# A change to a kernel

A Trainium2 kernel in raw Bass. Each change is traced through the code before it is run; then its result is given, and at the end why.

## The inputs

The reference program's inputs, by name, type and shape:

~~~text
x: float32 [4, 512, 512]
ctx_2048: float32 [4, 64, 512]
mask_BxS2_ik0: int32 [4, 64]
mask_BxS2_bf1: bool [4, 64]
L0_xattn_ln1_scale: float32 [512]
L0_xattn_ln1_offset: float32 [512]
L0_xattn_wq1: float32 [512, 2048]
L0_xattn_bq1: float32 [2048]
L0_xattn_wk1: float32 [512, 2048]
L0_xattn_bk1: float32 [2048]
L0_xattn_wv1: float32 [512, 2048]
L0_xattn_bv1: float32 [2048]
L0_xattn_wo1: float32 [2048, 512]
L0_xattn_bo1: float32 [512]
L0_xattn_bias_k1: float32 [1, 1, 16, 128]
L0_xattn_bias_v1: float32 [1, 1, 16, 128]
L0_xattn_ln2_scale: float32 [512]
L0_xattn_ln2_offset: float32 [512]
L0_xattn_wq2: float32 [512, 2048]
L0_xattn_bq2: float32 [2048]
L0_xattn_wk2: float32 [512, 2048]
L0_xattn_bk2: float32 [2048]
L0_xattn_wv2: float32 [512, 2048]
L0_xattn_bv2: float32 [2048]
L0_xattn_wo2: float32 [2048, 512]
L0_xattn_bo2: float32 [512]
L0_xattn_bias_k2: float32 [1, 1, 16, 128]
L0_xattn_bias_v2: float32 [1, 1, 16, 128]
L0_xattn_ln_mlp_scale: float32 [512]
L0_xattn_ln_mlp_offset: float32 [512]
L0_xattn_w_fc1: float32 [512, 2048]
L0_xattn_b_fc1: float32 [2048]
L0_xattn_w_fc2: float32 [2048, 512]
L0_xattn_b_fc2: float32 [512]
L1_xattn_w_q: float32 [512, 512]
L1_xattn_w_k: float32 [512, 512]
L1_xattn_w_v: float32 [512, 512]
L1_xattn_w_o: float32 [512, 512]
L1_xattn_alpha: float32 []
L2_xattn_q_w: float32 [512, 512]
L2_xattn_q_b: float32 [512]
L2_xattn_kv_w: float32 [512, 1024]
L2_xattn_kv_b: float32 [1024]
L2_xattn_out_w: float32 [512, 512]
L2_xattn_out_b: float32 [512]
L2_xattn_postnorm_w: float32 [512]
L2_xattn_mlp_w1: float32 [512, 2048]
L2_xattn_mlp_b1: float32 [2048]
L2_xattn_mlp_w2: float32 [2048, 512]
L2_xattn_mlp_b2: float32 [512]
L3_xattn_ln1_w: float32 [512]
L3_xattn_ln1_b: float32 [512]
L3_xattn_q_w: float32 [512, 512]
L3_xattn_q_b: float32 [512]
L3_xattn_k_w: float32 [512, 512]
L3_xattn_k_b: float32 [512]
L3_xattn_v_w: float32 [512, 512]
L3_xattn_v_b: float32 [512]
L3_xattn_cproj_w: float32 [512, 512]
L3_xattn_cproj_b: float32 [512]
L3_xattn_ln2_w: float32 [512]
L3_xattn_ln2_b: float32 [512]
L3_xattn_fc_w: float32 [512, 2048]
L3_xattn_fc_b: float32 [2048]
L3_xattn_proj_w: float32 [2048, 512]
L3_xattn_proj_b: float32 [512]
~~~

## The kernel

This version passes the check below. Parts that the changes do not touch are left out, as marked.

~~~python
from contextlib import ExitStack
import concourse.bass as bass
from concourse import mybir
F32 = mybir.dt.float32
F32R = mybir.dt.float32r
I32 = mybir.dt.int32
U8 = mybir.dt.uint8
ALU = mybir.AluOpType
ACT = mybir.ActivationFunctionType
AX = mybir.AxisListType
P = 128
B = 4
S = 512
C = 64
D = 512
KT = D // P
TOK = B * S
TILES = TOK // P
TPB = S // P
CTOK = B * C
F = 2048
FB = F // D
# ... lines 23 to 55 left out
class Net:
    def __init__(self, nc, ctx, dram):
        self.nc, self.ctx, self.dram, self.stage_sems = nc, ctx, dram, []
        self.x = self.sbuf("x", [P, TILES, D], F32)
# ... lines 60 to 103 left out
def l0_attentions(n):
# ... lines 105 to 113 left out
    with ExitStack() as mem:
# ... lines 115 to 126 left out
        learnt_all = n.sbuf("l0_learnt_all", [P, TILES, HG, GROUPS], F32, mem)
# ... lines 128 to 234 left out
        def _(pe):
            def prep_bank(G, i):
                if i >= TPB:
                    pe.wait_ge(prep_out[i % TPB], prep_outs(G, i - TPB))
                elif G:
# ... lines 240 to 250 left out
            def map_values(G):
                pe.wait_ge(s["wo_loaded"], 16 * (G + 1))
                for pair in range(HG // 2):
                    pe.wait_ge(prep_out[(VALUE_TILE + 2 * pair) % TPB], prep_outs(G, VALUE_TILE + 2 * pair))
                    pe.wait_ge(prep_out[(VALUE_TILE + 2 * pair + 1) % TPB], prep_outs(G, VALUE_TILE + 2 * pair + 1))
                    for b in range(B):
                        out = prep_bank(G, OUT_TILE + B * pair + b)
                        for part in range(4):
                            h, at = 2 * pair + part // 2, b * C + part % 2 * 32
                            last = pe.matmul(out[32 * part:32 * part + 32, :], values[:, h, at:at + 32], wo[:, h, :], start=True, stop=True)
                        last.then_inc(s["prep_done"], 1)
# ... lines 262 to 356 left out
            for G in range(ALL):
# ... lines 358 to 362 left out
                map_values(G)
# ... lines 364 to 407 left out
        def _(act):
# ... lines 409 to 421 left out
            def take_values(G, heads):
                for h in heads:
                    act.activation(values[:, h, :], prep_bank(G, VALUE_TILE + h)[:, 0:CTOK], ACT.Identity,
                                   bias=kind(G, "bv", 1, h)).then_inc(prep_out[h % TPB], 1)
# ... lines 426 to 449 left out
            def exps(G, b):
                act.wait_ge(s["shifted"], G * B + b + 1)
                act.activation(soft[:, b % 2, :, :, :], soft[:, b % 2, :, :, :], ACT.Exp, scale=SCALE).then_inc(s["exped"], 1)
# ... lines 453 to 465 left out
            for G in range(ALL):
                a, first = G // GROUPS, G % GROUPS == 0
                if G == 0:
                    take_keys(G, range(HG))
                    take_values(G, (0,))
# ... lines 471 to 473 left out
                take_values(G, (1, 2, 3))
# ... lines 475 to 486 left out
                exps(G, 0)
# ... lines 488 to 491 left out
                exps(G, 1)
# ... lines 493 to 496 left out
                exps(G, 2)
                take_turned(G, 2)
                exps(G, 3)
# ... lines 500 to 502 left out
                if G + 1 < ALL:
                    take_keys(G + 1, (2, 3))
                    take_values(G + 1, (0,))
        @block.vector
        def _(dve):
# ... lines 508 to 523 left out
            def scale_rows(a, b):
# ... lines 525 to 530 left out
                for j in range(TPB):
                    last = dve.tensor_scalar(row_at(b, j), n.x[:, b * TPB + j, :], mean_var[:, b, j, 0:1], spread[:, b, j:j + 1],
                                             ALU.subtract, ALU.mult)
                last.then_inc(s["rows_ready"], 1)
            def take_map(G, tiles):
                for i in tiles:
                    pair, b = i // B, i % B
                    dve.wait_ge(s["map_high"], (QUERY_TILE - OUT_TILE) * G + i + 1)
                    dve.tensor_tensor(map_lo[:, pair, b, :], wide[:, i % TPB, :], map_hi[:, pair, b, :].bitcast(F32), ALU.subtract)\
# ... lines 540 to 550 left out
            def split_learnt(a):
# ... lines 552 to 554 left out
                link(dve.tensor_tensor(learnt_low[:, :], learnt_sum[:, :], learnt_map[:, :].bitcast(F32), ALU.subtract))
# ... lines 556 to 558 left out
            def shift(G, b, between=lambda step: None):
# ... lines 560 to 577 left out
                dve.tensor_tensor(whole, whole, top[:, b % 2, :].unsqueeze(2).to_broadcast([P, TPB * HG, K1]), ALU.subtract)\
                    .then_inc(s["shifted"], 1)
            def normalise(G, b):
# ... lines 581 to 594 left out
                if g == GROUPS - 1:
# ... lines 596 to 602 left out
                    dve.tensor_tensor(mine[:, :, :, LOW:LOW + GROUPS], here, mine[:, :, :, 0:GROUPS], ALU.subtract).then_inc(s["stack_ready"], 1)
            def split_probs(G, b):
                for pair in range(HG // 2):
                    use = USE["turn", G // GROUPS, G % GROUPS, b, pair]
                    dve.wait_ge(s["turned_high"], high_uses(G, b, pair))
                    dve.tensor_tensor(probs_lo[:, b % 2, pair, :], turned[:, use % 2, :], probs_hi[:, b % 2, pair, :].bitcast(F32),
                                      ALU.subtract).then_inc(turned_out[use % 2], 1)
            def add_outs(G, b, first, end):
                for j in range(first, end):
                    tile, t = TPB * (G * B + b) + j, b * TPB + j
                    dve.wait_ge(s["out_done"], tile + 1)
                    dve.tensor_tensor(n.x[:, t, :], added[:, t % 2, :], n.x[:, t, :], ALU.add).then_inc(s["out_added"], 1)
# ... lines 615 to 623 left out
            for G in range(ALL):
# ... lines 625 to 639 left out
                normalise(G, 0)
# ... lines 641 to 646 left out
                normalise(G, 1)
                add_outs(G, 0, 0, 2)
                split_probs(G, 1)
                shift(G, 2, lambda step: add_outs(G, 0, 2 + step, 3 + step))
                normalise(G, 2)
                add_outs(G, 1, 0, 2)
                split_probs(G, 2)
                shift(G, 3, lambda step: add_outs(G, 1, 2 + step, 3 + step))
                if last and G + 1 < ALL:
                    moments(a + 1, 0)
                add_outs(G, 2, 0, 2)
                normalise(G, 3)
                split_probs(G, 3)
                add_outs(G, 2, 2, TPB)
                if last and G + 1 < ALL:
                    moments(a + 1, 1)
                add_outs(G, 3, 0, TPB)
# ... lines 664 to 667 left out
def l1_attention(n, preload):
# ... lines 669 to 672 left out
    with ExitStack() as mem:
# ... lines 674 to 711 left out
        def _(pe):
# ... lines 713 to 720 left out
            def turn_x(b):
                for k in range(KT):
                    i = WIDE["x", b, k]
                    if i >= 4:
                        pe.wait_ge(wide_free[i % 4], i // 4)
                    for j in range(TPB):
                        last = pe.transpose(wide[:, i % 4, j * P:(j + 1) * P], n.x[:, b * TPB + j, k * P:(k + 1) * P], n.ident[:, :])
                    last.then_inc(s["wide_done"], 1)
# ... lines 729 to 735 left out
            def map_values(two):
                if two == 0:
                    pe.wait_ge(s["wo_loaded"], 16)
                    all_taken("value")
                out = work_bank(("value_map", two))
                for k in range(KT):
                    for e in range(2):
                        b = 2 * two + e
                        last = pe.matmul(out[e * C:(e + 1) * C, :], values[:, k, b * C:(b + 1) * C], wo[:, k, :], start=k == 0, stop=k == KT - 1)
                last.then_inc(s["work_done"], 1)
            def logits(b, j):
                if j == 0:
                    if b == 0:
                        all_taken("key_map")
                    for k in range(KT):
                        i = WIDE["x", b, k]
                        pe.wait_ge(wide_free[i % 4], i // 4 + 1)
                    if b >= 2:
                        pe.wait_ge(s["shifted"], b - 1)
                for k in range(KT):
                    last = pe.matmul(score[:, b % 2, j * C:(j + 1) * C], turned_x[:, b % 2, k, j * P:(j + 1) * P],
                                     key_map[:, k, b * C:(b + 1) * C], start=k == 0, stop=k == KT - 1)
                if j == TPB - 1:
                    last.then_inc(s["logits_done"], 1)
            def turn_probs(b):
                pe.wait_ge(s["probs_ready"], b + 1)
                if b >= 2:
                    pe.wait_ge(s["probs_taken"], b - 1)
                else:
                    pe.wait_ge(wide_free[b % 2], PER_BANK)
                for t in range(TPB):
                    last = pe.transpose(wide[:, b % 2, t * P:(t + 1) * P], probs[:, b % 2, t, :, :].rearrange("p two c -> p (two c)"), n.ident[:, :])
                last.then_inc(s["probs_turned"], 1)
            def out(b, t):
                if t == 0:
                    pe.wait_ge(s["probs_taken"], b + 1)
                    pe.wait_ge(map_copied[b], 16)
                use = b * TPB + t
                bank = 2 + use % 2
                if use < 2:
                    pe.wait_ge(wide_free[bank], PER_BANK)
                else:
                    pe.wait_ge(s["out_added"], use - 1)
                left = probs_T[:, b % 2, t * P:(t + 1) * P]
                pe.matmul(wide[:, bank, :], left, value_map[:, b, 0, :], start=True, stop=False)
                pe.matmul(wide[:, bank, :], left, value_map[:, b, 1, :], start=False, stop=True).then_inc(s["out_done"], 1)
            turn_x(0)
            turn_x(1)
            project("key", wk, "wk_loaded", n.ctx_f)
# ... lines 785 to 805 stand in the diff
            turn_probs(3)
            for t in range(TPB):
                out(3, t)
        @block.scalar
        def _(act):
            def take_work(kind, to):
                for m in range(KT):
                    use = (kind, m)
                    act.wait_ge(s["work_done"], WORK[use] + 1)
                    if kind == "value":
                        last = act.activation(to[:, m, :], work[:, WORK[use] % 2, 0:CTOK], ACT.Identity, scale=alpha[:, :])
                    else:
                        last = act.copy(to[:, m, :], work[:, WORK[use] % 2, 0:CTOK])
                    last.then_inc(work_free[WORK[use] % 2], 1)
            def take_x(b):
                for k in (0, 2):
                    i = WIDE["x", b, k]
                    act.wait_ge(s["wide_done"], i + 1)
                    if b >= 2:
                        act.wait_ge(s["logits_done"], b - 1)
                    act.copy(turned_x[:, b % 2, k, :], wide[:, i % 4, :]).then_inc(wide_free[i % 4], 1)
            def high_map(two):
                use = ("value_map", two)
                act.wait_ge(s["work_done"], WORK[use] + 1)
                for b in (2 * two, 2 * two + 1):
                    act.copy(value_map[half_of(b), b, 0, :], work[half_of(b), WORK[use] % 2, :]).then_inc(s["map_high"], 1)
            def exps(b):
                act.wait_ge(s["shifted"], b + 1)
                act.activation(soft[:, b % 2, :, :], soft[:, b % 2, :, :], ACT.Exp, scale=SCALE).then_inc(s["exped"], 1)
            def high_probs(b):
                act.wait_ge(s["probs_turned"], b + 1)
                if b >= 2:
                    act.wait_ge(s["out_done"], (b - 1) * TPB)
                act.copy(probs_T[:, b % 2, :], wide[:, b % 2, :]).then_inc(s["probs_high"], 1)
            act.wait_ge(s["alpha_loaded"], 16)
            take_x(0)
# ... lines 842 to 856 stand in the diff
        @block.vector
        def _(dve):
            links = [0]
            def link(instruction):
                links[0] += 1
                instruction.then_inc(s["chain"], 1)
                dve.wait_ge(s["chain"], links[0])
            def take_x(b):
                for k in (1, 3):
                    i = WIDE["x", b, k]
                    dve.wait_ge(s["wide_done"], i + 1)
                    if b >= 2:
                        dve.wait_ge(s["logits_done"], b - 1)
                    dve.tensor_copy(turned_x[:, b % 2, k, :], wide[:, i % 4, :]).then_inc(wide_free[i % 4], 1)
            def take_keys():
                for m in range(KT):
                    use = ("key", m)
                    dve.wait_ge(s["work_done"], WORK[use] + 1)
                    dve.tensor_copy(keys[:, m, :], work[:, WORK[use] % 2, 0:CTOK]).then_inc(work_free[WORK[use] % 2], 1)
            def low_map(two):
                use = ("value_map", two)
                for b in (2 * two, 2 * two + 1):
                    dve.wait_ge(s["map_high"], b + 1)
                    dve.tensor_tensor(value_map[half_of(b), b, 1, :], work[half_of(b), WORK[use] % 2, :],
                                      value_map[half_of(b), b, 0, :].bitcast(F32), ALU.subtract).then_inc(s["map_ready"], 1)
            def low_probs(b):
                dve.wait_ge(s["probs_high"], b + 1)
                low = slice(C, P)
                dve.tensor_tensor(probs_T[low, b % 2, :], wide[low, b % 2, :], probs_T[low, b % 2, :].bitcast(F32), ALU.subtract)\
                    .then_inc(s["probs_taken"], 1)
            def rows_max(b):
                u = b % 2
                dve.wait_ge(s["logits_done"], b + 1)
                link(dve.tensor_reduce(top[:, u, :], scores(b), AX.X, ALU.max))
                dve.tensor_tensor(soft[:, u, :, :], scores(b), top[:, u, :].unsqueeze(2).to_broadcast([P, TPB, C]), ALU.subtract)\
                    .then_inc(s["shifted"], 1)
            def scores(b):
                return score[:, b % 2, 0:TPB * C].rearrange("p (t c) -> p t c", t=TPB)
            def normalise(b):
                u = b % 2
                dve.wait_ge(s["exped"], b + 1)
                link(dve.tensor_reduce(total[:, u, :], soft[:, u, :, :], AX.X, ALU.add))
                link(dve.reciprocal(inverse[:, u, :], total[:, u, :]))
                if b >= 2:
# ... lines 901 to 931 stand in the diff
def l2_attention_stage(n, tag, weights, rows):
    nc = n.nc
    KEYS = S + C
    CHUNKS = S // P + 1
    GROUPS = H // 4
    ALL = B * GROUPS
    TILES_OF = 4 * TPB
    RING = 3
    ROW, LAST = 96, 99
    INV = 1.0 / HD
    with ExitStack() as mem:
        wq, wk, wv, wo = weights
        bq_scaled = n.sbuf(f"{tag}_bq_scaled", [P, 16], F32, mem)
        bv_row, bo_row = n.sbuf(f"{tag}_bv_row", [P, D], F32, mem), n.sbuf(f"{tag}_bo_row", [P, D], F32, mem)
        keep = n.sbuf(f"{tag}_keep", [1, CTOK], I32, mem)
        mask = n.sbuf(f"{tag}_mask", [1, CTOK], F32R, mem)
        ones = n.sbuf(f"{tag}_ones", [P, HD], F32, mem)
        source = n.sbuf(f"{tag}_source", [P, KT, KEYS], F32, mem)
        projected = n.sbuf(f"{tag}_projected", [P, 2, 2, KEYS], F32, mem)
        q_parts = n.sbuf(f"{tag}_q_parts", [P, 2, S], F32R, mem)
        k_parts = n.sbuf(f"{tag}_k_parts", [P, 2, KEYS], F32R, mem)
# ... lines 953 to 1031 left out
        def _(pool):
# ... lines 1033 to 1051 left out
            def split(g):
# ... lines 1053 to 1059 left out
                pool.tensor_tensor(q_parts[:, 1, :], q, q_parts[:, 0, :].bitcast(F32), ALU.subtract)
                pool.tensor_tensor(k_parts[:, 1, :], k, k_parts[:, 0, :].bitcast(F32), ALU.subtract).then_inc(s["parts_ready"], 1)
# ... lines 1062 to 1076 left out
        def _(pe):
# ... lines 1078 to 1155 left out
            def logits(g, i):
# ... lines 1157 to 1159 left out
                if i == 0:
# ... lines 1161 to 1163 left out
                    elif g % GROUPS == 1 and g > 1:
# ... lines 1165 to 1220 left out
            for i in range(TILES_OF):
                logits(0, i)
# ... lines 1223 to 1226 left out
            for g in range(ALL):
                for c in range(TPB):
                    for j in range(4):
                        logits_across(g, c, j)
                        if g + 1 < ALL:
                            logits(g + 1, TPB * c + j)
# ... lines 1233 to 1254 left out
        def _(act):
# ... lines 1256 to 1285 left out
            def exps(g, c):
                if CHUNKS * g + c >= RING:
                    act.wait_ge(s["mix_done"], CHUNKS * g + c - RING + 1)
                if c == 3 or c == 4:
                    act.wait_ge(s["pair_summed"], 2 * g + 1)
                elif g:
                    act.wait_ge(s["pair_summed"], 2 * g)
                for j in range(4):
                    use = across_use(g, c, j)
                    act.wait_ge(s["across_done"], use + 1)
                    act.activation(weighed[0:height(c), (CHUNKS * g + c) % RING, j, :], across[0:height(c), use % 2, :], ACT.Exp)\
                        .then_inc(s["across_read"], 1)
                    if turns(g) and c == 0:
                        take_next(g, j)
# ... lines 1300 to 1305 left out
            for g in range(ALL):
                for c in range(CHUNKS):
                    exps(g, c)
# ... lines 1309 to 1317 left out
        def _(dve):
# ... lines 1319 to 1321 left out
            def split(g):
# ... lines 1323 to 1330 left out
                dve.tensor_tensor(q_parts[:, 1, :], q, q_parts[:, 0, :].bitcast(F32), ALU.subtract)
                dve.tensor_tensor(k_parts[:, 1, :], k, k_parts[:, 0, :].bitcast(F32), ALU.subtract).then_inc(s["parts_ready"], 1)
            def take_values(b):
                for c in range(CHUNKS):
                    dve.wait_ge(s["values_done"], CHUNKS * b + c + 1)
                    dve.tensor_tensor(values[0:height(c), c, :], slot_bank[VALUE_BANK[c]][0:height(c), :], bv_row[0:height(c), :], ALU.add)\
                        .then_inc(s["values_out"], 1)
# ... lines 1338 to 1344 left out
            def split_tops(g):
# ... lines 1346 to 1353 left out
                dve.tensor_tensor(top_parts[:, :, :, 2], top[:, :, :], top_parts[:, :, :, 1], ALU.subtract).then_inc(s["top_split"], 1)
# ... lines 1355 to 1359 left out
            def normalise(g):
                m, b = g % GROUPS, g // GROUPS
                dve.wait_ge(s["inverse_ready"], 4 * (g + 1))
                if b and m == 0:
                    dve.wait_ge(s["out_done"], TPB * b)
                dve.tensor_tensor(mixed[:, m, :], gathered[:, :], inverse[:, :], ALU.mult).then_inc(s["mixed_ready"], 1)
            def add_out(b):
                dve.wait_ge(s["rows_ready"], TPB * (b + 1))
                for t in range(TPB):
                    dve.wait_ge(s["out_done"], TPB * b + t + 1)
                    dve.tensor_tensor(rows[:, t, :], slot_bank[OUT_BANK[t]], rows[:, t, :], ALU.add).then_inc(s["out_added"], 1)
            split(0)
            take_values(0)
# ... lines 1373 to 1376 left out
            for g in range(ALL):
                m, b = g % GROUPS, g // GROUPS
                late = g % GROUPS != 0
                for i in range(TILES_OF):
# ... lines 1381 to 1384 left out
                    if late and i == 9:
                        normalise(g - 1)
                if g + 1 < ALL:
                    split_tops(g + 1)
                if m == GROUPS - 1:
                    for quarter in range(4):
                        invert(g, quarter)
                    normalise(g)
                    if b + 1 < B:
                        take_values(b + 1)
                    add_out(b)
# ... lines 1396 to 1415 left out
def l3_attention(n):
# ... lines 1417 to 1420 left out
    with ExitStack() as mem:
# ... lines 1422 to 1457 left out
        def tokens_of(b, half):
            tiles = tiles_of(b, half)
            return slice(tiles[0] * P, (tiles[-1] + 1) * P)
# ... lines 1461 to 1473 left out
        def _(pool):
            pool.memset(keys[:, :, :, :, :], 0.0).then_inc(s["keys_zeroed"], 1)
            for k in range(KT):
                pool.wait_ge(s["wq_high"], k + 1)
                pool.tensor_tensor(wq_lo[:, k, :], wq_raw[:, k, :], wq_hi[:, k, :].bitcast(F32), ALU.subtract).then_inc(s["wq_split"], 1)
            pool.memset(values[:, :, :, :], 0.0).then_inc(s["values_zeroed"], 1)
            pool.wait_ge(s["wo_loaded"], 16)
            for k in range(KT):
                pool.tensor_copy(wo_hi[:, k, :], wo_raw[:, k, :]).then_inc(s["wo_high"], 1)
                pool.wait_ge(s["wo_high"], k + 1)
                pool.tensor_tensor(wo_lo[:, k, :], wo_raw[:, k, :], wo_hi[:, k, :].bitcast(F32), ALU.subtract).then_inc(s["wo_split"], 1)
# ... lines 1485 to 1491 left out
        def _(pe):
# ... lines 1493 to 1536 left out
            def logits(b, t):
                i = b * TPB + t
                if t == 0:
                    use = ("query", b, GROUPS - 1)
                    pe.wait_ge(work_free[WORK[use] % 2], work_uses(use))
                if i >= 2:
                    pe.wait_ge(s["logits_read"], i - 1)
                if i == 0:
                    use = ("key", GROUPS - 1)
                    pe.wait_ge(work_free[WORK[use] % 2], work_uses(use))
                for m in range(GROUPS):
                    last = pe.matmul(score[:, i % 2, m * 4 * C:(m + 1) * 4 * C], queries[:, b % 2, m, t * P:(t + 1) * P],
                                     keys[:, m, b, :, :].rearrange("p h c -> p (h c)"), start=True, stop=True)
                last.then_inc(s["logits_done"], 1)
# ... lines 1551 to 1599 left out
            logits(0, 0)
            logits(0, 1)
            for b in range(B):
                more = b + 1 < B
                if b:
                    turn_and_mix(b - 1)
                    logits(b, 2)
                if more:
# ... lines 1608 to 1613 left out
                if more:
# ... lines 1615 to 1618 left out
                else:
                    logits(b, 2)
                    project_values(1)
                logits(b, 3)
                if b:
                    out_tile(b - 1, 2)
                if more:
# ... lines 1626 to 1629 left out
                if more:
                    logits(b + 1, 0)
                    logits(b + 1, 1)
# ... lines 1633 to 1637 left out
        def _(act):
# ... lines 1639 to 1659 left out
            def exps(b, t):
                act.wait_ge(s["shifted"], b * TPB + t + 1)
                act.activation(probs[:, b % 2, t, :, :], probs[:, b % 2, t, :, :], ACT.Exp, scale=SCALE).then_inc(s["exped"], 1)
# ... lines 1663 to 1678 left out
            for b in range(B):
                more = b + 1 < B
# ... lines 1681 to 1694 left out
                exps(b, 0)
                exps(b, 1)
# ... lines 1697 to 1699 left out
                elif more:
                    take_norm(b + 1, 0)
                    take_norm(b + 1, 1)
                exps(b, 2)
                if more and b:
                    take_norm(b + 1, 2)
                    take_norm(b + 1, 3)
                if not more:
# ... lines 1708 to 1713 left out
                exps(b, 3)
                if more:
# ... lines 1716 to 1730 left out
        def _(dve):
# ... lines 1732 to 1743 left out
            def scale_rows(b):
# ... lines 1745 to 1748 left out
                for j in range(TPB):
                    last = dve.tensor_scalar(rows[:, j, :], n.x[:, b * TPB + j, :], mean_var[:, b, j, 0:1], spread[:, b, j:j + 1],
                                             ALU.subtract, ALU.mult)
# ... lines 1752 to 1765 left out
            def lows(b, k):
                use = ("norm", b, k)
                dve.wait_ge(s["scaled_ready"], b * KT + k + 1)
                dve.tensor_tensor(norm_lo[:, k, :], turned[:, TURNED[use] % 2, :], norm_hi[:, k, :].bitcast(F32), ALU.subtract)\
                    .then_inc(turned_free[TURNED[use] % 2], 1)
            def take_values(two):
                use = ("value", two)
                if two == 0:
                    dve.wait_ge(s["bv_loaded"], 16)
                    dve.wait_ge(s["values_zeroed"], 1)
                dve.wait_ge(s["work_done"], WORK[use] + 1)
                for e in range(2):
                    here = slice(e * C, (e + 1) * C)
                    for odd in range(2):
                        source = work[here, WORK[use] % 2, :].rearrange("p (a o d) -> p a o d", o=2, d=HD)[:, :, odd, :]
                        bias = bv_row[here, :].rearrange("p (a o d) -> p a o d", o=2, d=HD)[:, :, odd, :]
                        last = dve.tensor_tensor(values[odd * C:(odd + 1) * C, 2 * two + e, :, odd * HD:(odd + 1) * HD], source, bias, ALU.add)
                last.then_inc(work_free[WORK[use] % 2], 1)
            def shift(b, t):
# ... lines 1785 to 1797 left out
                dve.tensor_tensor(mine, mine, top[:, t % 2, :].unsqueeze(2).to_broadcast([P, H, C]),
                                  ALU.subtract).then_inc(s["shifted"], 1)
            def normalise(b, t):
                mine = probs[:, b % 2, t, :, :]
                dve.wait_ge(s["exped"], b * TPB + t + 1)
                link(dve.tensor_reduce(total[:, t % 2, :], mine, AX.X, ALU.add))
                link(dve.reciprocal(inverse[:, t % 2, :], total[:, t % 2, :]))
                dve.tensor_tensor(mine, mine, inverse[:, t % 2, :].unsqueeze(2).to_broadcast([P, H, C]), ALU.mult)\
                    .then_inc(s["probs_ready"], 1)
            def split_mixed(b, m, half=0):
                use, tokens = ("mix", b, m, half), tokens_of(b, half)
                dve.wait_ge(s["mixed_high"], splits_before(b, half, m) + 1)
                dve.tensor_tensor(mixed_lo[:, m, tokens], work[:, WORK[use] % 2, tokens], mixed_hi[:, m, tokens].bitcast(F32), ALU.subtract)\
                    .then_inc(work_free[WORK[use] % 2], 1)
            def add_out(b, t):
                use = ("out", b, t)
                dve.wait_ge(s["bias_added"], b * TPB + t + 1)
                dve.wait_ge(s["work_done"], WORK[use] + 1)
                dve.tensor_tensor(n.x[:, b * TPB + t, :], work[:, WORK[use] % 2, :], n.x[:, b * TPB + t, :], ALU.add)\
                    .then_inc(work_free[WORK[use] % 2], 1)
            moments(0)
            scale_rows(0)
            take_mask()
            lows(0, 0)
            take_keys(0)
            lows(0, 1)
            lows(0, 2)
            take_keys(1)
            lows(0, 3)
            take_keys(2)
            take_keys(3)
            moments(1)
            moments(2)
            moments(3)
            scale_rows(1)
            for b in range(B):
                more = b + 1 < B
                shift(b, 0)
                if b:
                    split_mixed(b - 1, 0)
                    split_mixed(b - 1, 1)
# ... lines 1839 to 1844 stand in the diff
                    split_mixed(b - 1, 3)
                normalise(b, 0)
# ... lines 1847 to 1852 stand in the diff
                shift(b, 2)
                if b:
                    add_out(b - 1, 0)
                    if more:
# ... lines 1857 to 1873 stand in the diff
                    scale_rows(b + 2)
                if not more:
                    for m in range(GROUPS):
                        split_mixed(b, m, 0)
                normalise(b, 3)
                if b and more:
                    add_out(b - 1, 3)
            add_out(B - 1, 0)
            add_out(B - 1, 1)
            for m in range(GROUPS):
                split_mixed(B - 1, m, 1)
            add_out(B - 1, 2)
            add_out(B - 1, 3)
def mlp_stage(n, tag, scale, offset, row, first, second, bias, activation, kind="layer", eps=1e-5, src_dram=None, kept=None, out_dram=None):
    nc = n.nc
    with ExitStack() as mem:
        norm_hi, norm_lo = (n.sbuf(f"{tag}_norm_{w}", [P, KT, TOK], F32R, mem) for w in ("hi", "lo"))
        raw1 = n.sbuf(f"{tag}_raw1", [P, KT, D], F32, mem)
        w1h, w1l = (n.sbuf(f"{tag}_{w}", [P, KT, D], F32R, mem) for w in ("w1h", "w1l"))
        raw2 = n.sbuf(f"{tag}_raw2", [P, KT, D], F32, mem)
        w2h, w2l = (n.sbuf(f"{tag}_{w}", [P, KT, D], F32R, mem) for w in ("w2h", "w2l"))
        hh, hl = (n.sbuf(f"{tag}_{w}", [P, 2, KT, S], F32R, mem) for w in ("hh", "hl"))
        hidden = n.sbuf(f"{tag}_hidden", [P, 2, S], F32, mem)
        rows = (kept if kept is not None else n.sbuf(f"{tag}_rows0", [P, TPB, D], F32, mem), n.sbuf(f"{tag}_rows1", [P, TPB, D], F32, mem))
        bias_row = n.sbuf(f"{tag}_bias_row", [P, D], F32, mem)
        stats = n.sbuf(f"{tag}_stats", [P, B, TPB, 6], F32, mem)
        mean_var = n.sbuf(f"{tag}_mean_var", [P, B, TPB, 2], F32, mem)
        second_moment, deviation, inverse = (n.sbuf(f"{tag}_{w}", [P, B, TPB], F32, mem) for w in ("second", "deviation", "inverse"))
        up, down = n.psum(f"{tag}_up", [P, KT, S], mem), n.psum(f"{tag}_down", [P, TPB, D], mem)
        rows_loaded = [n.sem(f"{tag}_rows_loaded{c}") for c in range(B)] if src_dram is not None else None
        raw1_loaded, raw2_loaded, bias_loaded = n.sem(f"{tag}_raw1_loaded"), n.sem(f"{tag}_raw2_loaded"), n.sem(f"{tag}_bias_loaded")
        chain, variance_ready, deviation_ready = n.sem(f"{tag}_chain"), n.sem(f"{tag}_variance"), n.sem(f"{tag}_deviation")
        rows_ready, tile_turned = n.sem(f"{tag}_rows_ready"), n.sem(f"{tag}_turned")
        scaled_ready, low_ready = n.sem(f"{tag}_scaled"), n.sem(f"{tag}_low")
        w1_high, w1_ready = n.sem(f"{tag}_w1_high"), n.sem(f"{tag}_w1_ready")
        w2_high, w2_ready = n.sem(f"{tag}_w2_high"), n.sem(f"{tag}_w2_ready")
        up_done, hidden_ready = n.sem(f"{tag}_up_done"), n.sem(f"{tag}_hidden_ready")
        hidden_high, hidden_split = n.sem(f"{tag}_hidden_high"), n.sem(f"{tag}_hidden_split")
        down_done, down_added, bias_added = n.sem(f"{tag}_down_done"), n.sem(f"{tag}_down_added"), n.sem(f"{tag}_bias_added")
        stored = n.sem(f"{tag}_stored") if out_dram is not None else None
# ... lines 1914 to 1919 stand in the diff
        @block.sync
        def _(sp):
            def load_rows(c, buffer):
                e = element(c)
                sp.dma_start(buffer, src_dram[:, e * TPB:(e + 1) * TPB, :]).then_inc(rows_loaded[c], 16)
            sp.dma_start(raw1[:, :, :], n.block(first, 0)).then_inc(raw1_loaded, 16)
            if src_dram is not None:
                load_rows(1, rows[1][:, :, :])
                load_rows(3, raw2[:, :, :])
                sp.dma_start(bias_row[:, :], n.row_broadcast(row)).then_inc(bias_loaded, 16)
                sp.wait_ge(tile_turned, KT)
                load_rows(2, rows[0][:, :, :])
                sp.wait_ge(rows_ready, B)
                sp.dma_start(raw2[:, :, :], n.block(second, 0)).then_inc(raw2_loaded, 16)
            else:
# ... lines 1935 to 1959 stand in the diff
                t = element(i // TPB) * TPB + i % TPB
                pool.tensor_tensor(n.x[:, t, :], n.x[:, t, :], bias_row[:, :], ALU.add).then_inc(bias_added, 1)
        @block.tensor
        def _(pe):
            def turn(c):
                pe.wait_ge(rows_ready, c + 1)
                for k in range(KT):
                    if c >= 2:
                        pe.wait_ge(low_ready, (c - 1) * KT + k + 1)
                    for j in range(TPB):
                        last = pe.transpose(turned_bank(c, k)[:, j * P:(j + 1) * P], rows[c % 2][:, j, k * P:(k + 1) * P], n.ident[:, :])
# ... lines 1971 to 1982 stand in the diff
                                        (norm_hi[:, k, c * S:(c + 1) * S], norm_lo[:, k, c * S:(c + 1) * S]),
                                        k == 0, k == KT - 1)
# ... lines 1985 to 1991 stand in the diff
                        pe.wait_ge(low_ready, (B - 1) * KT + j + 1)
                    if f or c:
                        pe.wait_ge(down_added, f * DOWNS + (c - 1) * TPB + j + 1)
                    for m in range(KT):
                        last = product3(pe, down[:, j, :],
                                        (hh[:, c % 2, m, j * P:(j + 1) * P], hl[:, c % 2, m, j * P:(j + 1) * P]),
                                        (w2h[:, m, :], w2l[:, m, :]), m == 0, m == KT - 1)
                    last.then_inc(down_done, 1)
            turn(0)
            ups(0, 0, (0, 1))
            turn(1)
            ups(0, 0, (2, 3))
            ups(0, 1, (0, 1))
            turn(2)
            ups(0, 1, (2,))
            turn(3)
            ups(0, 1, (3,))
            downs(0, 0)
            for c in range(1, B):
                if c + 1 < B:
                    ups(0, c + 1)
                downs(0, c)
            for f in range(1, FB):
# ... lines 2015 to 2020 left out
        def _(act):
# ... lines 2022 to 2055 left out
            for f in range(1, FB):
# ... lines 2057 to 2059 left out
        def _(dve):
# ... lines 2061 to 2066 left out
            def source(c, j):
                return (rows[0], rows[1], rows[0], raw2)[c][:, j, :] if src_dram is not None else n.x[:, c * TPB + j, :]
# ... lines 2069 to 2077 left out
                    link(dve.tensor_tensor(second_moment[:, c, :], second_moment[:, c, :], mean_var[:, c, :, 1], ALU.add))
                    dve.tensor_scalar(second_moment[:, c, :], second_moment[:, c, :], eps, None, ALU.add).then_inc(variance_ready, 1)
                else:
                    dve.tensor_scalar(second_moment[:, c, :], mean_var[:, c, :, 1], eps, None, ALU.add).then_inc(variance_ready, 1)
            def scale_rows(c):
                dve.wait_ge(deviation_ready, c + 1)
                link(dve.reciprocal(inverse[:, c, :], deviation[:, c, :]))
                if c >= 2:
                    dve.wait_ge(tile_turned, KT * (c - 1))
                for j in range(TPB):
                    if kind == "rms":
                        last = dve.tensor_scalar(rows[c % 2][:, j, :], source(c, j), inverse[:, c, j:j + 1], None, ALU.mult)
                    else:
                        last = dve.tensor_scalar(rows[c % 2][:, j, :], source(c, j), mean_var[:, c, j, 0:1],
                                                 inverse[:, c, j:j + 1], ALU.subtract, ALU.mult)
                last.then_inc(rows_ready, 1)
            def lows(c):
                for k in range(KT):
                    here = slice(c * S, (c + 1) * S)
                    dve.wait_ge(scaled_ready, c * KT + k + 1)
                    dve.tensor_tensor(norm_lo[:, k, here], turned_bank(c, k), norm_hi[:, k, here].bitcast(F32), ALU.subtract)\
                        .then_inc(low_ready, 1)
# ... lines 2100 to 2111 stand in the diff
                    i = f * UPS + c * KT + m
                    dve.wait_ge(hidden_ready, i + 1)
                    if m == 0 and (f or c >= 2):
                        dve.wait_ge(down_done, f * DOWNS + (c - 1) * TPB)
                    dve.tensor_copy(hh[:, c % 2, m, :], hidden[:, i % 2, :]).then_inc(hidden_high, 1)
                    dve.wait_ge(hidden_high, i + 1)
                    dve.tensor_tensor(hl[:, c % 2, m, :], hidden[:, i % 2, :], hh[:, c % 2, m, :].bitcast(F32),
                                      ALU.subtract).then_inc(hidden_split, 1)
            def add_downs(f, c):
                for j in range(TPB):
                    i, t = c * TPB + j, element(c) * TPB + j
                    if f == 0:
                        dve.wait_ge(bias_added, i + 1)
                    dve.wait_ge(down_done, f * DOWNS + i + 1)
                    dve.tensor_tensor(n.x[:, t, :], down[:, j, :], n.x[:, t, :], ALU.add).then_inc(down_added, 1)
            moments(0)
            scale_rows(0)
            moments(1)
            lows(0)
            scale_rows(1)
            moments(2)
            moments(3)
# ... lines 2134 to 2143 left out
            for f in range(FB):
# ... lines 2145 to 2147 left out
                for c in range(0 if f else 1, B):
                    if c + 1 < B:
                        split_hidden(f, c + 1)
                    if f + 1 < FB and c == B - 2:
# ... lines 2152 to 2177 left out
def l3_mlp(n):
    mlp_stage(n, "l3m", "l3m_scale", "l3m_offset", "l3_b2", "l3_fc1", "l3_fc2", "l3_b1", ACT.Gelu_apprx_tanh,
              out_dram=n.dram["out"].rearrange("(t p) d -> p t d", p=P))
STAGES = (l0_attentions, l0_mlp, l1_and_l2,
          l3_attention, l3_mlp)
def kernel(**inputs):
# ... lines 2184 to 2217 left out
    dram = {k: nc.dram_tensor(f"in_{k}", v.shape, types[str(v.dtype)], kind="ExternalInput").ap() for k, v in arrays.items()}
    dram["out"] = nc.dram_tensor("out_0", (TOK, D), F32, kind="ExternalOutput").ap()
    for tag in ("l0a", "l0b"):
        dram[f"{tag}_scratch"] = nc.dram_tensor(f"{tag}_scratch", (H, D), F32).ap()
    dram["l2_rows"] = nc.dram_tensor("l2_rows_dram", (P, TILES, D), F32).ap()
# ... lines 2223 to 2225 left out
~~~

## The check

Each version is built for the chip and then run in the instruction-level simulator with its race detector on. The run must end, and the outputs must be finite and agree with the reference within bounds. A version can fail by a data race, a semaphore race, a deadlock, NaN or inf, wrong values, a read of memory that it has not written, or a refusal by the build. The simulator fills memory that was never written with NaN and refuses most reads of bytes that still belong to an earlier tile.

## Change 1, to the kernel above

~~~diff
--- before.py
+++ after.py
@@ -785,21 +785,27 @@
             project("value", wv, "wv_loaded", n.ctx_f)
             all_taken("key")
             project("key_map", wq, "wq_loaded", keys)
-            map_values(0)
             for j in range(TPB):
                 logits(0, j)
+            map_values(0)
             for j in range(TPB):
                 logits(1, j)
             turn_x(2)
+            turn_x(3)
+            turn_probs(0)
+            logits(2, 0)
+            logits(2, 1)
+            out(0, 0)
+            logits(2, 2)
+            out(0, 1)
+            logits(2, 3)
+            out(0, 2)
+            turn_probs(1)
+            out(0, 3)
             map_values(1)
-            turn_x(3)
-            for b in range(2):
-                turn_probs(b)
-                logits(b + 2, 0)
-                for t in range(TPB):
-                    if t + 1 < TPB:
-                        logits(b + 2, t + 1)
-                    out(b, t)
+            for t in range(TPB):
+                logits(3, t)
+                out(1, t)
             turn_probs(2)
             for t in range(TPB):
                 out(2, t)
@@ -842,15 +848,15 @@
             take_x(1)
             take_work("value", values)
             take_work("key_map", key_map)
+            exps(0)
             high_map(0)
-            exps(0)
             exps(1)
             take_x(2)
-            high_map(1)
             take_x(3)
             high_probs(0)
             exps(2)
             high_probs(1)
+            high_map(1)
             exps(3)
             high_probs(2)
             high_probs(3)
@@ -901,31 +907,33 @@
                     dve.wait_ge(s["probs_turned"], b - 1)
                 dve.tensor_tensor(probs[:, u, :, :, :], soft[:, u, :, :].unsqueeze(2).to_broadcast([P, TPB, 2, C]),
                                   inverse[:, u, :].unsqueeze(2).unsqueeze(3).to_broadcast([P, TPB, 2, C]), ALU.mult).then_inc(s["probs_ready"], 1)
-            def add_outs(b):
-                for j in range(TPB):
+            def add_outs(b, tiles=range(TPB)):
+                for j in tiles:
                     t = b * TPB + j
                     dve.wait_ge(s["out_done"], t + 1)
                     dve.tensor_tensor(n.x[:, t, :], wide[:, 2 + t % 2, :], n.x[:, t, :], ALU.add).then_inc(s["out_added"], 1)
             take_x(0)
             take_x(1)
             take_keys()
+            rows_max(0)
             low_map(0)
-            rows_max(0)
+            normalise(0)
             rows_max(1)
-            normalise(0)
             take_x(2)
-            normalise(1)
-            low_map(1)
             take_x(3)
             low_probs(0)
-            add_outs(0)
+            normalise(1)
+            add_outs(0, (0, 1))
             rows_max(2)
+            low_probs(1)
+            add_outs(0, (2, 3))
             normalise(2)
-            low_probs(1)
-            add_outs(1)
+            low_map(1)
+            add_outs(1, (0, 1, 2))
             rows_max(3)
+            low_probs(2)
+            add_outs(1, (3,))
             normalise(3)
-            low_probs(2)
             add_outs(2)
             low_probs(3)
             add_outs(3)
@@ -1839,6 +1847,7 @@
                 else:
                     lows(b + 1, 0)
                     lows(b + 1, 1)
+                    take_values(0)
                 shift(b, 1)
                 if b:
                     split_mixed(b - 1, 2)
@@ -1847,6 +1856,7 @@
                 if b == 0:
                     lows(b + 1, 2)
                     lows(b + 1, 3)
+                    take_values(1)
                 elif more:
                     lows(b + 1, 0)
                     lows(b + 1, 1)
@@ -1857,17 +1867,14 @@
                         lows(b + 1, 2)
                         lows(b + 1, 3)
                         add_out(b - 1, 1)
-                else:
-                    take_values(0)
                 normalise(b, 1)
                 if not more:
                     add_out(b - 1, 1)
-                if b == 0:
-                    take_values(1)
+                elif b:
+                    add_out(b - 1, 2)
                 shift(b, 3)
-                if b:
+                if not more:
                     add_out(b - 1, 2)
-                if not more:
                     add_out(b - 1, 3)
                 normalise(b, 2)
                 if b + 2 < B:
@@ -1914,6 +1921,8 @@
         UPS, DOWNS = B * KT, B * TPB
         def element(c):
             return (c + B - 1) % B if src_dram is not None else c
+        def splits(f):
+            return KT + f
         def turned_bank(c, k):
             return up[:, k, :] if c == 0 else down[:, k, :]
         block = mem.enter_context(nc.Block())
@@ -1935,25 +1944,30 @@
                 sp.dma_start(raw2[:, :, :], n.block(second, 0)).then_inc(raw2_loaded, 16)
                 sp.dma_start(bias_row[:, :], n.row_broadcast(row)).then_inc(bias_loaded, 16)
             for f in range(1, FB):
-                sp.wait_ge(w1_ready, f)
+                sp.wait_ge(w1_ready, splits(f - 1))
                 sp.dma_start(raw1[:, :, :], n.block(first, f)).then_inc(raw1_loaded, 16)
-                sp.wait_ge(w2_ready, f)
+                sp.wait_ge(w2_ready, splits(f - 1))
                 sp.dma_start(raw2[:, :, :], n.block(second, f)).then_inc(raw2_loaded, 16)
             if out_dram is not None:
-                for c in range(B):
+                for c in range(B - 1):
                     sp.wait_ge(down_added, (FB - 1) * DOWNS + (c + 1) * TPB)
                     sp.dma_start(out_dram[:, c * TPB:(c + 1) * TPB, :], n.x[:, c * TPB:(c + 1) * TPB, :]).then_inc(stored, 16)
-                sp.wait_ge(stored, 16 * B)
+                for t in range(TILES - TPB, TILES):
+                    sp.wait_ge(down_added, (FB - 1) * DOWNS + t + 1)
+                    sp.dma_start(out_dram[:, t, :], n.x[:, t, :]).then_inc(stored, 16)
+                sp.wait_ge(stored, 16 * (B - 1 + TPB))
         @block.gpsimd
         def _(pool):
             pool.wait_ge(raw1_loaded, 16)
-            pool.tensor_copy(w1h[:, :, :], raw1[:, :, :]).then_inc(w1_high, 1)
-            pool.wait_ge(w1_high, 1)
-            pool.tensor_tensor(w1l[:, :, :], raw1[:, :, :], w1h[:, :, :].bitcast(F32), ALU.subtract).then_inc(w1_ready, 1)
+            for k in range(KT):
+                pool.tensor_copy(w1h[:, k, :], raw1[:, k, :]).then_inc(w1_high, 1)
+                pool.wait_ge(w1_high, k + 1)
+                pool.tensor_tensor(w1l[:, k, :], raw1[:, k, :], w1h[:, k, :].bitcast(F32), ALU.subtract).then_inc(w1_ready, 1)
             pool.wait_ge(raw2_loaded, 16)
-            pool.tensor_copy(w2h[:, :, :], raw2[:, :, :]).then_inc(w2_high, 1)
-            pool.wait_ge(w2_high, 1)
-            pool.tensor_tensor(w2l[:, :, :], raw2[:, :, :], w2h[:, :, :].bitcast(F32), ALU.subtract).then_inc(w2_ready, 1)
+            for k in range(KT):
+                pool.tensor_copy(w2h[:, k, :], raw2[:, k, :]).then_inc(w2_high, 1)
+                pool.wait_ge(w2_high, k + 1)
+                pool.tensor_tensor(w2l[:, k, :], raw2[:, k, :], w2h[:, k, :].bitcast(F32), ALU.subtract).then_inc(w2_ready, 1)
             pool.wait_ge(bias_loaded, 16)
             pool.wait_ge(low_ready, B * KT)
             for i in range(TILES):
@@ -1971,12 +1985,14 @@
                     last.then_inc(tile_turned, 1)
             def ups(f, c, blocks=range(KT)):
                 for m in blocks:
-                    if m == 0 and c == 0:
-                        pe.wait_ge(w1_ready, f + 1)
+                    if m == 0 and c == 0 and f:
+                        pe.wait_ge(w1_ready, splits(f))
                     if f or c:
                         pe.wait_ge(hidden_ready, f * UPS + (c - 1) * KT + m + 1)
                     for k in range(KT):
                         if m == 0 and f == 0:
+                            if c == 0:
+                                pe.wait_ge(w1_ready, k + 1)
                             pe.wait_ge(low_ready, c * KT + k + 1)
                         last = product3(pe, up[:, m, :],
                                         (w1h[:, k, m * P:(m + 1) * P], w1l[:, k, m * P:(m + 1) * P]),
@@ -1985,7 +2001,7 @@
                     last.then_inc(up_done, 1)
             def downs(f, c):
                 if c == 0:
-                    pe.wait_ge(w2_ready, f + 1)
+                    pe.wait_ge(w2_ready, splits(f))
                 pe.wait_ge(hidden_split, f * UPS + (c + 1) * KT)
                 for j in range(TPB):
                     if f == 0 and c == 0:
@@ -2100,12 +2116,12 @@
             def split_w1(f):
                 dve.wait_ge(raw1_loaded, 16 * (f + 1))
                 dve.tensor_copy(w1h[:, :, :], raw1[:, :, :]).then_inc(w1_high, 1)
-                dve.wait_ge(w1_high, f + 1)
+                dve.wait_ge(w1_high, splits(f))
                 dve.tensor_tensor(w1l[:, :, :], raw1[:, :, :], w1h[:, :, :].bitcast(F32), ALU.subtract).then_inc(w1_ready, 1)
             def split_w2(f):
                 dve.wait_ge(raw2_loaded, 16 * (f + 1))
                 dve.tensor_copy(w2h[:, :, :], raw2[:, :, :]).then_inc(w2_high, 1)
-                dve.wait_ge(w2_high, f + 1)
+                dve.wait_ge(w2_high, splits(f))
                 dve.tensor_tensor(w2l[:, :, :], raw2[:, :, :], w2h[:, :, :].bitcast(F32), ALU.subtract).then_inc(w2_ready, 1)
             def split_hidden(f, c, blocks=range(KT)):
                 for m in blocks:
~~~

### Trace

1. Hunks in order.
- l1 tensor: `map_values(0)` follows `logits(0, *)`. `turn_x(3)`, `turn_probs(0)`, `logits(2, *)` and `out(0, *)` interleave. `map_values(1)` goes after `out(0, 3)`. PSUM `wide`, `score`, `work`.
- l1 scalar: `exps(0)` before `high_map(0)`; `high_map(1)` after `high_probs(1)`.
- l1 vector: new order, and `add_outs` takes a tile list.
- l3 attention vector: `take_values(0)`, `take_values(1)` and `add_out(b - 1, 2)` move earlier.
- MLP: `splits(f) = KT + f`. The first w1/w2 split is cut by k. Thresholds on `w1_ready`, `w2_ready`, `w1_high`, `w2_high` change. The last store is cut by tile, with a new `stored` total.

2. l1, first stretch. PE runs `logits(0, *)` after `all_taken("key_map")`, then `map_values(0)`. Vector `rows_max(0)` needs `logits_done` 1, which is met, and gives `shifted` 1. Scalar `exps(0)` gives `exped` 1; then `high_map(0)` needs `map_values(0)`, which waits on nothing later. Vector `low_map(0)` needs `map_high` 1 and 2, then `normalise(0)` needs `exped` 1. `rows_max(1)` needs `logits_done` 2, and PE issues `logits(1, *)` with no wait on shifts. `exps(1)` needs `shifted` 2. This stretch proceeds.

3. Does `turn_x(3)` before `turn_probs(0)` cycle? `turn_x(2)` has i = 8..11 and needs `wide_free` 2, given by `take_x(0)` and `take_x(1)`. `turn_x(3)` has i = 12..15 and needs 3, given by `take_x(2)`, which scalar reaches after `exps(1)` and vector after `rows_max(1)`. `take_x(2)` overwrites `turned_x[:, 0]` behind `logits_done` 1; `take_x(3)` overwrites half 1 behind `logits_done` 2. Both counts exist before `turn_x(2)`.

4. `turn_probs(0)` overwrites `wide` bank 0: it waits `wide_free[0]` for `PER_BANK`. Bank 0 carries i = 0, 4, 8, 12, so four drains; the constant's own line is left out. `probs_ready` 1 comes from `normalise(0)`. `logits(2, 0)` needs `wide_free` 3 and `shifted` 1, so score bank 0 is no longer read.

5. Batch 0 outs. `out(0, 0)` needs `probs_taken` 1 (`high_probs(0)` then `low_probs(0)`) and `map_copied[0]`. The latter's DMA lies in left-out lines. If it waits per batch or per pair on `map_ready`, `low_map(0)` suffices; a wait for all four maps would block, but nothing printed shows one.
`out(0, 2)`, use 2, needs `out_added` 1. Vector has by then `low_probs(0)`, `normalise(1)` (`exped` 2), `add_outs(0, (0, 1))`, which needs `out_done` 1 and 2 only. `out(0, 1)` is after `logits(2, 2)`, which does not wait on vector. `out(0, 3)` needs `out_added` 2, met.

6. Does `rows_max(2)` before `low_probs(1)` block? It needs `logits_done` 3, given by `logits(2, 3)`, ahead of `out(0, 2)`. It gives `shifted` 3; scalar `exps(2)` runs, then `high_probs(1)` needs `turn_probs(1)`, which needs `probs_ready` 2 from `normalise(1)`. Then `low_probs(1)` passes, and `add_outs(0, (2, 3))` takes `out_done` 3 and 4. `soft[:, 0]` is rewritten by `rows_max(2)` behind `logits_done` 3, which PE gives after `turn_probs(0)` has waited for `probs_ready` 1 from `normalise(0)`, and `exped` 1 covered scalar's use.

7. Middle. `map_values(1)` follows `out(0, 3)`; scalar `high_map(1)` follows `high_probs(1)` and gives `map_high` 3, 4. Vector `normalise(2)` needs `exped` 3 and `probs_turned` 1; `low_map(1)` then passes. PE `logits(3, 0)` needs `wide_free` 4 and `shifted` 2. `out(1, 0)` is use 4: `out_added` 3; `out(1, 1)` needs 4; `out(1, 2)` needs 5; `out(1, 3)` needs 6. `add_outs(1, (0, 1, 2))` raises it to 7 and needs only `out_done` 7. `logits(3, 3)` precedes `out(1, 3)`, so `rows_max(3)` does not depend on it.

8. Last part. `turn_probs(2)` needs `probs_ready` 3 and `probs_taken` 1. `high_probs(2)` follows `exps(3)` (`shifted` 4) and waits `out_done` 4, protecting `probs_T[:, 0]`. Vector `low_probs(2)` comes before `add_outs(1, (3,))`: `turn_probs(2)` needs `out(1, 3)` issued, which needed 6 adds, and 7 are done. `out(2, 0)` needs 7, `out(2, 1)` needs 8 from `add_outs(1, (3,))`, and `out(2, 2)` needs 9, after `normalise(3)` (`exped` 4, `probs_turned` 2). `turn_probs(3)` and `high_probs(3)` with `out_done` 8 follow. No cycle among printed waits.

9. PSUM collisions in l1. The Trainium skill page on PSUM makes any two engines in one bank and quadrant an error. Low passes wait for `probs_high` or `map_high`; for maps the two batches lie in different halves chosen by `half_of(b)`. `out` rewrites bank 2 or 3 only after `out_added >= use - 1`, the add of use - 2. Each `logits` column group opens and closes before the next matmul of that bank, so interleaving with `out` in another bank cuts no accumulation.

10. l3 attention. `take_values(0)` now stands before `shift(0, 1)` and `lows(1, 2)`. Could `project_values(0)` wait for those? Its place on PE is left out. `project_values(1)` prints after `logits(b, 2)`, in the arm that must be batch 0. `logits(0, 2)` needs `logits_read` 1, from `shift(0, 0)`, so `take_values(1)` before `shift(0, 2)` finds its producer if value 0 is out. A stall needs value 0 to sit behind `logits(0, 3)`; no printed line says so. `take_values` keeps its waits on `bv_loaded`, `values_zeroed` and `work_done`.

11. `add_out(b - 1, 2)` for b = 1, 2 sits before `shift(b, 3)`. PE issues `logits(b, 3)`, needing `logits_read` 4b + 2 from `shift(b, 1)`, then `out_tile(b - 1, 2)`. Neither needs `shift(b, 3)`. For b = 3 the adds are tile 0 after `shift(3, 2)`, tile 1 after `normalise(3, 1)`, then 2 and 3 after `shift(3, 3)`; each tile is added once.

12. MLP counts. Pool raises `w1_high` and `w1_ready` to 4, w2 likewise. Vector block f = 1 makes each 5 = `splits(1)`, f = 3 makes 7 = `splits(3)`. SP for f = 1 waits 4, for f = 3 waits 6 = `splits(2)`: raw buffers are reloaded only after the previous split. Vector's first increment is behind `raw1_loaded` 32, itself behind ready 4, so no wait can mix pool's and vector's increments.

13. Does PE read `w1h` early? For f = 0, c = 0, m = 0 it waits `w1_ready` k + 1; pool raises that on the low subtraction, after waiting `w1_high` k + 1 for the high copy. That own-engine wait is what the GPSIMD page demands at most. m = 1 follows with all four seen. f = 1 waits 5. `downs(0, 0)` waits `w2_ready` 4. Left-out scalar lines might wait on these; not shown.

14. Stores. `element(c)` is c, as `src_dram` is None for l3m. Batches 0..2 wait 52, 56, 60; tiles 12..15 wait 61..64, matching `add_downs` order. `out_dram[:, t, :]` and `n.x[:, t, :]` are both [128, 512]. The final total is 16 * 7 = 112, three plus four DMAs.

15. Weighing: no printed wait closes a cycle and no access lost its guard. The riskiest new access is the per-k read of `w1h` and `w1l`, closed by `pe.wait_ge(w1_ready, k + 1)`. Residual doubt lies in the unseen map copy waits and the place of `project_values(0)`, either of which would hang. The forecast is a pass.

Verdict before the run: it passes the check (chance of passing: 85 in 100).

### Result

The version passed the check. It also gave the right result on a Trainium2 chip.

## Why change 1 passed

A near version deadlocked:

~~~text
DeadlockException: Deadlock detected!
simulate(): machine quiescent with 42 timeline(s) still parked — deadlock:
  core 0 I-8500: parked on SemWait { wait: SyncWait { sync_type: semaphore, id: 110, ant_name: Some("l1_map_ready"), wait_mode: sem_ge_imm, wait_value: Some(3), wait_reg: None }, receive_overhead_ns: 0 }
  core 0 I-8685: parked on SemWait { wait: SyncWait { sync_type: semaphore, id: 126, ant_name: Some("l1_wide_free0"), wait_mode: sem_ge_imm, wait_value: Some(4), wait_reg: None }, receive_overhead_ns: 29 }
~~~

From that version to this one:

~~~diff
--- before.py
+++ after.py
@@ -792,6 +792,6 @@
                 logits(1, j)
             turn_x(2)
+            turn_x(3)
             turn_probs(0)
-            turn_x(3)
             logits(2, 0)
             logits(2, 1)
@@ -853,6 +853,6 @@
             exps(1)
             take_x(2)
+            take_x(3)
             high_probs(0)
-            take_x(3)
             exps(2)
             high_probs(1)
@@ -921,7 +921,7 @@
             rows_max(1)
             take_x(2)
+            take_x(3)
+            low_probs(0)
             normalise(1)
-            low_probs(0)
-            take_x(3)
             add_outs(0, (0, 1))
             rows_max(2)
~~~

The tight place is `turn_probs(0)`, which overwrites `wide` bank 0 and first runs `pe.wait_ge(wide_free[b % 2], PER_BANK)`. The drains of that bank come from `take_x`, one per batch; the fourth belongs to `take_x(3)`, k = 0, on scalar. It needs the transposes of `turn_x(3)`.

Here PE issues `turn_x(3)` before `turn_probs(0)`, and scalar runs `take_x(3)` before `high_probs(0)`, so the fourth drain depends on nothing later.

The near version broke both orders. PE stood at `turn_probs(0)` with `turn_x(3)` behind it in its own program. Scalar stood at `high_probs(0)`, waiting for `probs_turned` 1, with `take_x(3)` behind it. By the code either order alone closes a cycle (each alone: not run).

The message shows `l1_wide_free0` parked at 4, most likely this PE wait; it does not name the instruction. `l1_map_ready` parked at 3 is likely downstream: `low_map(1)` comes later and never ran.

The deciding rule is from the code: each engine's program runs in order, so a wait may not need an increment that only a later instruction of the same engine makes possible. The message confirms the value 4.

The trace in hindsight. The forecast was right. Steps 3 and 4 decided it: `turn_x(3)` needs nothing from `turn_probs(0)`, and bank 0 needs "four drains". They never said that the fourth drain makes the order compulsory, nor that scalar must run `take_x(3)` before `high_probs(0)`. Step 15 ranked the per-k `w1h` read as riskiest, although the near version failed in `wide`. 

Step 4 inferred `PER_BANK` from a left-out line; the message's 4 supports it. Steps 5, 10 and 13 rested on left-out lines. The pass settles their doubts as to a hang: the `map_copied` waits, the place of `project_values(0)` and the scalar waits in the MLP. The parked `map_ready` wait of 3 also shows a wait that needs fewer than all four maps.

To carry over. When transposes and drains that share a PSUM bank are reordered, find for each wait on a drain count the instruction that gives the last drain, and check that it and its producer stand ahead of the wait, and of whatever depends on it, in every engine's program.
